# A change to a kernel

A Trainium2 kernel in raw Bass. Each change is traced through the code before it is run; then its result is given, and at the end why.

## The inputs

The reference program's inputs, by name, type and shape:

~~~text
L0_attn_x: float32 [4, 512, 256]
L0_attn_W_xproj: float32 [96, 256]
L0_attn_W_dt: float32 [256, 64]
L0_attn_b_dt: float32 [256]
L0_attn_A_log: float32 [256, 16]
L0_attn_D_param: float32 [256]
L0_ffn_gate_w: float32 [16, 256]
L0_ffn_expert_gate_up: float32 [16, 352, 256]
L0_ffn_expert_down: float32 [16, 256, 176]
L0_ffn_shared_gate_up: float32 [1408, 256]
L0_ffn_shared_down: float32 [256, 704]
L0_ffn_shared_gate_vec: float32 [1, 256]
L1_attn_in_proj_w: float32 [1344, 256]
L1_attn_conv_w: float32 [768, 4]
L1_attn_conv_b: float32 [768]
L1_attn_dt_bias: float32 [64]
L1_attn_A_log: float32 [64]
L1_attn_D: float32 [64]
L1_attn_norm_w: float32 [512]
L1_attn_out_proj_w: float32 [256, 512]
L1_ffn_gate_w: float32 [16, 256]
L1_ffn_w1: bfloat16 [16, 176, 256]
L1_ffn_w2: bfloat16 [16, 256, 176]
L1_ffn_w3: bfloat16 [16, 176, 256]
L1_ffn_sw1: bfloat16 [352, 256]
L1_ffn_sw2: bfloat16 [256, 352]
L1_ffn_sw3: bfloat16 [352, 256]
~~~

## The kernel

This version passes the check below. Parts that the changes do not touch are left out, as marked.

~~~python
from contextlib import ExitStack
import numpy as np
import concourse.bass as bass
from concourse import mybir
F32 = mybir.dt.float32
BF16 = mybir.dt.bfloat16
F16 = mybir.dt.float16
I32 = mybir.dt.int32
U32 = mybir.dt.uint32
ALU = mybir.AluOpType
ACT = mybir.ActivationFunctionType
X = mybir.AxisListType.X
P = 128
NB, L, D = 4, 512, 256
T = NB * L
TT = T // P
KD = D // P
# ... lines 18 to 37 left out
    def done(self, ins):
        ins.then_inc(self.sem, 1)
        self.n += 1
        return self.now
# ... lines 42 to 53 left out
def _program(nc, a, out, ctx):
    def sem(name):
        return ctx.enter_context(nc.semaphore(name))
    def sb(name, shape, dt=F32, at=ctx):
        return at.enter_context(nc.sbuf_tensor(name, shape, dt))
    bank = ctx.enter_context(nc.psum_tensor("bank", [P, 8, 512], F32))
    ident = sb("ident", [P, P])
    ones = sb("ones", [P, P])
    before = sb("before", [P, P])
# ... lines 63 to 90 left out
    vec, sca, poo = Tally(sem("vec")), Tally(sem("sca")), Tally(sem("poo"))
# ... lines 92 to 159 left out
    def layernorm_tensor(pe, l, xn):
# ... lines 161 to 163 left out
        for g in range(KD * TT // 4):
# ... lines 165 to 168 left out
            for j in range(4):
                last = nc.tensor.transpose(bank[:, g % 4, j * P:(j + 1) * P], xn[:, 4 * q + j, k * P:(k + 1) * P], ident[:, :])
# ... lines 171 to 175 left out
    def clear_sums(sp):
        sp.wait_ge(consts_ready, 1)
        for to in (sum1_d, sum0_d[1]):
            sp.dma_start(to.rearrange("(t p) d -> p t d", p=P), yo[:, 0:1, :].to_broadcast([P, TT + 1, D])).then_inc(cleared, 16)
# ... lines 180 to 216 left out
    def route_by_token_tensor(pe, l, m):
        s = ly[l]
        pe.wait_ge(s.logits, 2)
        for j in range(4):
            last = nc.tensor.transpose(bank[:, 6, j * P:(j + 1) * P], m["wide"][:, j * P:(j + 1) * P], ident[:, :])
# ... lines 222 to 244 left out
    def route_scores_vector(v, l, nr, m):
# ... lines 246 to 251 left out
        if l == 0:
            vec.done(nc.vector.tensor_reduce(m["mx"], logits[:, :, 0:E], X, ALU.max))
            v.wait_ge(vec.sem, vec.now)
            nc.vector.tensor_tensor(score, logits[:, :, 0:E], m["mx"].unsqueeze(2).to_broadcast([P, TT, E]),
# ... lines 256 to 278 left out
    def route_mask_vector(v, l, K, m):
# ... lines 280 to 282 left out
        vec.done(nc.vector.tensor_tensor(score, score, m["mx"].unsqueeze(2).to_broadcast([P, TT, E]), ALU.mult))
        flat = chosen.rearrange("p t k e -> p (t k) e")
        vec.done(nc.vector.tensor_tensor(flat, m["idx"].rearrange("p t k -> p (t k)").unsqueeze(2).to_broadcast([P, TT * K, E]),
                                         iota[:, None, 0:E].to_broadcast([P, TT * K, E]), ALU.is_equal))
# ... lines 287 to 291 left out
    def route_count_vector(v, l, m):
# ... lines 293 to 300 left out
        vec.done(nc.vector.tensor_tensor(m["cmp"], incl[:, :, TT - 1:TT].to_broadcast([P, E, E]),
                                         iota128[:, None, :].to_broadcast([P, E, E]), ALU.is_gt))
# ... lines 303 to 309 left out
    def route_tiles_vector(v, l, m):
# ... lines 311 to 313 left out
        vec.done(nc.vector.tensor_tensor(m["q_cmp"], m["tile_end"].unsqueeze(1).to_broadcast([P, NT, E]),
                                         iota[:, 0:NT, None].to_broadcast([P, NT, E]), ALU.is_le))
        vec.done(nc.vector.scalar_tensor_tensor(pos, m["ntile"].unsqueeze(2).to_broadcast([P, E, TT]), float(P), pos,
# ... lines 317 to 339 left out
    def route_rows_vector(v, l, K, m, n0, n1):
        v.wait_ge(vec.sem, vec.now)
        n = n1 - n0
        vec.done(nc.vector.tensor_tensor(m["row_1h"][:, n0:n1, :], m["row_f"][:, n0:n1].unsqueeze(2).to_broadcast([P, n, P]),
                                         iota[:, None, :].to_broadcast([P, n, P]), ALU.is_equal))
    def route_tile_rows_vector(v, l, K, m, n0, n1):
# ... lines 346 to 348 left out
        vec.done(nc.vector.tensor_tensor(m["tile_1h"][:, n0:n1, :], m["tile_f"][:, n0:n1].unsqueeze(2).to_broadcast([P, n, NT]),
                                         iota[:, None, 0:NT].to_broadcast([P, n, NT]), ALU.is_equal))
    def route_token_rows_vector(v, l, K, m, t0, t1):
# ... lines 352 to 355 left out
        last = nc.vector.tensor_tensor(by_token, by_token, token_id[:, t0:t1, None].to_broadcast([P, t1 - t0, K * NT]), ALU.mult)
# ... lines 357 to 370 left out
    def route_vector(v, l, K, nr, m):
# ... lines 372 to 377 left out
        if l == 0:
            vec.done(nc.vector.tensor_reduce(m["mx"], logits[:, :, 0:E], X, ALU.max))
            v.wait_ge(vec.sem, vec.now)
            nc.vector.tensor_tensor(score, logits[:, :, 0:E], m["mx"].unsqueeze(2).to_broadcast([P, TT, E]),
# ... lines 382 to 400 left out
        vec.done(nc.vector.tensor_tensor(score, score, m["mx"].unsqueeze(2).to_broadcast([P, TT, E]), ALU.mult))
        chosen = m["chosen"]
        flat = chosen.rearrange("p t k e -> p (t k) e")
        vec.done(nc.vector.tensor_tensor(flat, idx.rearrange("p t k -> p (t k)").unsqueeze(2).to_broadcast([P, TT * K, E]),
                                         iota[:, None, 0:E].to_broadcast([P, TT * K, E]), ALU.is_equal))
# ... lines 406 to 417 left out
        vec.done(nc.vector.tensor_tensor(m["cmp"], incl[:, :, TT - 1:TT].to_broadcast([P, E, E]),
                                         iota128[:, None, :].to_broadcast([P, E, E]), ALU.is_gt))
# ... lines 420 to 426 left out
        vec.done(nc.vector.tensor_tensor(m["q_cmp"], m["tile_end"].unsqueeze(1).to_broadcast([P, NT, E]),
                                         iota[:, 0:NT, None].to_broadcast([P, NT, E]), ALU.is_le))
        v.wait_ge(vec.sem, vec.now)
        vec.done(nc.vector.tensor_reduce(m["q_sum"], m["q_cmp"], X, ALU.add))
        vec.done(nc.vector.scalar_tensor_tensor(pos, m["ntile"].unsqueeze(2).to_broadcast([P, E, TT]), float(P), pos,
# ... lines 432 to 452 left out
        vec.done(nc.vector.tensor_tensor(m["row_1h"], m["row_f"].unsqueeze(2).to_broadcast([P, n, P]),
                                         iota[:, None, :].to_broadcast([P, n, P]), ALU.is_equal))
        vec.done(nc.vector.tensor_tensor(m["tile_1h"], m["tile_f"].unsqueeze(2).to_broadcast([P, n, NT]),
                                         iota[:, None, 0:NT].to_broadcast([P, n, NT]), ALU.is_equal))
        v.wait_ge(vec.sem, vec.now)
        by_token = m["tile_1h"].rearrange("p (t k) q -> p t (k q)", k=K)
        nc.vector.tensor_tensor(by_token, by_token,
                                token_id[:, :, None].to_broadcast([P, TT, K * NT]), ALU.mult).then_inc(s.onehots, 1)
# ... lines 461 to 467 left out
        at = [0]
# ... lines 469 to 605 left out
    with ExitStack() as c0:
# ... lines 607 to 637 left out
        after = M0 + m0["words"]
# ... lines 639 to 672 left out
        def side_scalar(act, n):
# ... lines 674 to 676 left out
            elif n >= 2 * NB:
                c, hf = divmod(n - 2 * NB, 2)
                at = slice(c * 512, (c + 1) * 512)
# ... lines 680 to 683 left out
        def side_vector(v, n):
            if NB <= n < 2 * NB:
                at = slice((n - NB) * 512, (n - NB + 1) * 512)
# ... lines 687 to 698 left out
            elif n >= 2 * NB:
                c, hf = divmod(n - 2 * NB, 2)
                at = slice(c * 512, (c + 1) * 512)
# ... lines 702 to 738 left out
        def phase0_scalar(act):
# ... lines 740 to 755 left out
            for bp in range(2):
                for hf in range(2):
                    at = slice(bp * LB, (bp + 1) * LB)
                    nc.scalar.activation(dx[:, hf, at], dx[:, hf, at], ACT.Ln, bias=1.0).then_inc(z_log, 1)
        def phase0_vector(v):
# ... lines 761 to 804 left out
            for j in range(4):
                bp, hf = divmod(j, 2)
                at = slice(bp * LB, (bp + 1) * LB)
# ... lines 808 to 819 left out
        def unit_views(u):
            n, bp, hf = u // 4, u // 2 % 2, u % 2
            return n, hf, slice(bp * LB, (bp + 1) * LB)
# ... lines 823 to 826 left out
        def rows_product(pe, row, first, pair, full):
            bp = pair % 2
            for f in range(2):
                at = slice(bp * LB + f * 512, bp * LB + f * 512 + 512)
                last = nc.tensor.matmul(bank[:, first + f, :], pick[:, row:row + 1].to_broadcast([96, P]), parts[:, at],
                                        start=True, stop=True)
            last.then_inc(full, 1)
# ... lines 834 to 841 left out
        def x_transposes(pe, q):
# ... lines 843 to 845 left out
            for k in range(KD):
                last = nc.tensor.transpose(bank[:, XB, k * P:(k + 1) * P], xg[:, q % 5, k * P:(k + 1) * P], ident[:, :])
# ... lines 848 to 854 left out
        def hid_transposes(pe, q):
# ... lines 856 to 858 left out
            for h in range(2):
                last = nc.tensor.transpose(bank[0:FH, HY, h * P:(h + 1) * P], hid[:, q % 2, h * FH:(h + 1) * FH], ident[:, :])
# ... lines 861 to 1006 left out
        def sums0_load(sp):
            for k in range(2):
                sp.wait_ge(s.added[k], 16 * (NT0 // 2))
            for b in range(NB):
                rows = slice(4 * b, 4 * b + 4)
                for to, src in zip((odd_sum, x0), sum0_d[::-1]):
                    sp.dma_start(to[:, rows, :], src[b * L:(b + 1) * L, :].rearrange("(t p) d -> p t d", p=P)).then_inc(x_back[b], 16)
        def scan_out_tensor(pe):
            pe.wait_ge(s.y_ready, NT0)
            for t in range(TT):
# ... lines 1017 to 1022 left out
                nc.tensor.matmul(bank[:, XB + t % 4, 0:D], ident[:, :], odd_sum[:, t, :], start=True, stop=False)
                for hf in range(2):
                    last = nc.tensor.matmul(bank[:, XB + t % 4, hf * P:(hf + 1) * P], y[:, t // 8, hf, t % 8 * P:(t % 8 + 1) * P], ident[:, :],
# ... lines 1026 to 1032 left out
                nc.vector.tensor_tensor(x0[:, t, :], bank[:, XB + t % 4, 0:D], x0[:, t, :], ALU.add).then_inc(yT_free, 1)
                if t:
                    v.wait_ge(yT_free, t)
                    vec.done(nc.vector.bn_stats(stats[:, t - 1, :], x0[:, t - 1, :]))
            v.wait_ge(yT_free, TT)
            vec.done(nc.vector.bn_stats(stats[:, TT - 1, :], x0[:, TT - 1, :]))
    HEADS, HD, NS, C1, Q = 64, 8, 128, 768, 64
    DI = HEADS * HD
    NEVER = -1e38
    G1 = DI // P
    HP = HEADS // 2
    CH = L // Q
    PAIRS = CH // 2
    WF, WR = KD * 2 * FI + 2 * D, 3
    with ExitStack() as c1a, ExitStack() as c1:
        q1 = ly[1]
        w_in = sb("w_in", [P, KD, DI + C1], F32, c1)
        w_dt1 = sb("w_dt1", [P, KD, 2, HP], F32, c1)
        w_out = sb("w_out", [P, G1, D], F32, c1)
        norm_w = sb("norm_w", [P, G1], F32, c1)
        d_head = sb("d_head", [P, G1], F32, c1)
        conv_w = sb("conv_w", [P, C1 // P, 4], F32, c1)
        conv_b = sb("conv_b", [P, C1 // P], F32, c1)
        dt_b = sb("dt_b", [P, 2], F32, c1)
        a1 = sb("a1", [P, 2], F32, c1)
        SEG = Q + 24 + 6
        seg_l = sb("seg_l", [SEG, 2, G1, P], BF16, c1)
# ... lines 1060 to 1067 stand in the diff
        l1_c = areaD[:, 1024:2048].rearrange("p (k h t) -> p k h t", k=CH, h=2)
        e1 = areaD[:, 2048:3072].rearrange("p (h t) -> p h t", h=2)
        cT = areaD[:, 3072:4096].rearrange("p (h t) -> p h t", h=2)
        rest1 = areaD[:, 4096:5120].rearrange("p (h t) -> p h t", h=2)
        cp3 = areaD[:, 5120:6656].bitcast(BF16).rearrange("p (r k h t) -> p r k h t", r=3, k=CH, h=2)
        dtT, l1 = (z.rearrange("p k h t -> p h k t") for z in (dtT_c, l1_c))
        mm = areaD[:, 0:2048].rearrange("p (g c) -> p g c", g=4)
        hg = areaD[:, 2048:4096].rearrange("p (g t) -> p g t", g=G1)
        ex = areaD[:, 6144:7168].rearrange("p (r c) -> p r c", r=2)
        area1 = sb("area1", [P, 11776], F32, c1a)
        xn_tok1 = area1[:, 0:TT * D].rearrange("p (t d) -> p t d", t=TT)
        m1 = route_memory(area1[:, TT * D:], 1, K1, E)
        assert TT * D + m1["words"] + TT * E <= 11776
        m1["combine"] = area1[:, 11776 - TT * E:].rearrange("p (t e) -> p t e", e=E)
        F1 = -(-SI1 // P)
        wr1 = sb("wr1", [P, KD, WR_ROWS], F32, c1a)
        sg1 = sb("sg1", [P, KD, F1 * P], F32, c1a)
        su1 = sb("su1", [P, KD, F1 * P], F32, c1a)
        sd1 = sb("sd1", [P, F1, D], F32, c1a)
        shT1 = area1[:, 0:2 * F1 * 512].rearrange("p (f t) -> p f t", t=512)
        th1 = sb("th1", [P, 2, 512], F32, c1a)
        restart = sb("restart", [P, L], F32, c1a)
        c1a.close()
        cv = sb("cv", [P, 2, L], F32, c1)
        tb = sb("tb", [P, 2, L], F32, c1)
        xb = sb("xb", [P, 2, G1, L], F32, c1)
        xB = sb("xB", [P, 2, CH, 2, Q], F32, c1)
        xC = sb("xC", [P, 2, L], F32, c1)
        gz_odd = sb("gz_odd", [P, G1, L], F32, c1)
        gz = (areaD[:, 4096:6144].rearrange("p (g t) -> p g t", g=G1), gz_odd)
        sq = sb("sq", [P, G1, P], F32, c1)
        sq_sum = sb("sq_sum", [P, P], F32, c1)
        ob = sb("ob", [P, PAIRS, D + 2], F32, c1)
# ... lines 1101 to 1107 stand in the diff
                                                                areaD[:, 4096:5120], areaD[:, 5120:6144])]
        rs = sb("rs", [P, 4, PAIRS], F32, c1)
        def hk(z):
            return z.rearrange("p h (k t) -> p h k t", t=Q)
        cp_d = nc.dram_tensor("cp_d", (3, CH, NB * HP, 2 * Q), BF16).ap()
        dec_d = nc.dram_tensor("dec_d", (NB, CH, HP, 2), F32).ap()
        heads_d = [nc.dram_tensor(n, (HP, 2), F32).ap() for n in ("dt_b_d", "a_log_d")]
        heads_in, w_dt_ready, w_ssd, a_ready, consts1 = (sem(n) for n in ("heads_in", "w_dt_ready", "w_ssd", "a_ready", "consts1"))
        w_heads = sem("w_heads")
        dt_pe, dt_act, dt_dve = sem("dt_pe"), sem("dt_act"), sem("dt_dve")
        DT_TAKEN, DT_LOG, DT_E, DT_EXP = 2, 3, 4, 5
        DT_SUM, CP_READY, DT_W, W_READY = 1, 2, 3, 4
        heads_stored, dw_taken = sem("heads_stored"), sem("dw_taken")
        conv_sum, conv_tanh, conv_out, gate_th = (sem(n) for n in ("conv_sum", "conv_tanh", "conv_out", "gate_th"))
        xt_full, xt_used, st_full, s_ready, yo_full, m_ready, m_used = (
            sem(n) for n in ("xt_full", "xt_used", "st_full", "s_ready", "yo_full", "m_ready", "m_used"))
        y_tok, yt_full, y_read, hg_ready, sq_ready, ssq_in, ssq_out, x_done = (
            sem(n) for n in ("y_tok", "yt_full", "y_read", "hg_ready", "sq_ready", "ssq_in", "ssq_out", "x_done"))
        sq_summed = sem("sq_summed")
        crow_in = [sem(f"crow_in{k}") for k in range(2)]
        dec_in = [sem(f"dec_in{k}") for k in range(2)]
        ring_full = [sem(f"ring_full{k}") for k in range(2)]
        ring_free = [sem(f"ring_free{k}") for k in range(2)]
# ... lines 1131 to 1136 stand in the diff
        PARTS = 3 * (NT1 + 1)
        PIECES = [(0, "proj", n) for n in range(NPROJ)]
        for n in range(CHUNKS + 1):
            b, step = divmod(n, CH)
            if n < CHUNKS:
                PIECES.append((b, "gb", step))
            for g in range(G1):
                if n < CHUNKS:
                    PIECES.append((b, "seg", step, g))
                if b + 1 < NB and (step * G1 + g) % 3 == 1 and (step * G1 + g) // 3 < NPROJ:
                    PIECES.append((b + 1, "proj", (step * G1 + g) // 3))
            if n % 2 == 0 and n > 2:
                PIECES.append(((n - 4) // 2 // PAIRS, "out", (n - 4) // 2 % PAIRS))
        PIECES.append((NB - 1, "out", PAIRS - 1))
        AT = {name: n for n, name in enumerate(PIECES)}
        def make(pe, *name):
            k, n = AT[name] % 2, AT[name] // 2
            if n:
                pe.wait_ge(ring_free[k], n)
            return bank[:, k, :], ring_full[k]
        def take(eng, *name):
            k, n = AT[name] % 2, AT[name] // 2
            eng.wait_ge(ring_full[k], n + 1)
            return bank[:, k, :], ring_free[k]
        def taken(eng, *name):
            k, n = AT[name] % 2, AT[name] // 2
            eng.wait_ge(ring_free[k], n + 1)
        def state_of(eng, b, chunk):
            eng.wait_ge(s_ready, b * (CH - 1) + chunk)
        def group(b, step, g):
            return (b * CH + step) * G1 + g
        def proj_at(n, g, late):
            b, step = divmod(n, CH)
# ... lines 1170 to 1179 left out
        def expert_tensor(pe, n):
            q, part = divmod(n, 3)
            if part == 0 and q < NT1:
# ... lines 1183 to 1186 left out
                for k in range(KD):
                    last = nc.tensor.transpose(bank[:, eb, k * P:(k + 1) * P], xg[:, q % 4, k * P:(k + 1) * P], ident[:, :])
                last.then_inc(q1.xT_full, 1)
            if part == 1 and 1 <= q <= NT1:
                eb = EB + (q - 1) % 2
                pe.wait_ge(q1.hid_ready, q)
                for h in range(2):
                    last = nc.tensor.transpose(bank[0:FH, eb, h * P:(h + 1) * P], hid[:, (q - 1) % 2, h * FH:(h + 1) * FH], ident[:, :])
# ... lines 1195 to 1229 left out
        def expert_vector(v, n):
            q, part = divmod(n, 3)
            if part == 0 and 1 <= q <= NT1:
                par, eb = (q - 1) % 2, EB + (q - 1) % 2
                v.wait_ge(q1.tanh_ready, q)
                vec.done(nc.vector.scalar_tensor_tensor(act_t[:, par, :], act_t[:, par, :], 1.0, bank[:, eb, 0:FI], ALU.add, ALU.mult))
                v.wait_ge(vec.sem, vec.now)
                nc.vector.scalar_tensor_tensor(hid[:, par, :], act_t[:, par, :], 0.5, bank[:, eb, FI:2 * FI], ALU.mult, ALU.mult).then_inc(q1.hid_ready, 1)
# ... lines 1238 to 1241 left out
                if q >= WR:
                    sp.wait_ge(q1.y_full, q - WR + 1)
                for k in range(KD):
                    sp.dma_start(wgu_of(q, k), gu1_f[bass.ds(e, 1), k * P:(k + 1) * P, :].rearrange("e p f -> (e p) f")).then_inc(w_in_slot[q % WR], 16)
                sp.dma_start(wst[0:FH, q % WR, KD * 2 * FI:].rearrange("p (h d) -> p h d", h=2),
                             down1_f[bass.ds(e, 1), :, :].rearrange("e (h f) d -> f (e h) d", h=2)).then_inc(w_in_slot[q % WR], 16)
        def experts1_pool(pool):
            pool.wait_ge(q1.xn_stored, 32)
            for q in range(NT1 + 3):
                if q < NT1:
                    if q >= 4:
                        pool.wait_ge(q1.xT_ready, q - 3)
                    nc.gpsimd.indirect_dma_start(xg[:, q % 4, :], None, xn_d[1],
                                                 bass.IndirectOffsetOnAxis(ap=token_i[:, q:q + 1], axis=0)).then_inc(q1.gathered[q % 4], 16)
                if q >= 3:
                    scatter_add1(pool, q - 3)
        def scatter_add1(pool, q):
            pool.wait_ge(q1.y_ready, q + 1)
            if q:
                pool.wait_ge(q1.added[0], 16 * q)
            nc.gpsimd.indirect_dma_start(sum1_d, bass.IndirectOffsetOnAxis(ap=to_i[:, q:q + 1], axis=0),
                                         yo[:, q % 4, :], None, compute_op=ALU.add).then_inc(q1.added[0], 16)
        def scan1_constants(pool):
            sel = seg_l[:, :, :, :].rearrange("p s g (h t) -> p (s g) h t", t=Q)
            rows = slice(Q, SEG)
            poo.done(nc.gpsimd.memset(seg_l[:, :, :, :], 0.0))
# ... lines 1268 to 1274 stand in the diff
            poo.done(nc.gpsimd.affine_select(out=sel[0:Q], in_=sel[0:Q], compare_op=ALU.not_equal, fill=1.0,
                                             base=0, pattern=[[0, 4 * G1], [-1, Q]], channel_multiplier=1))
            by_group = crow[Q:Q + 24, :, :, :].rearrange("p s (g j) t -> p (s g) j t", j=8)
            for part in range(3):
                poo.done(nc.gpsimd.affine_select(out=by_group, in_=by_group, compare_op=ALU.not_equal, fill=-1.0,
                                                 base=-part * 8, pattern=[[0, 2 * G1], [-1, 8], [0, Q]], channel_multiplier=1))
                poo.done(nc.gpsimd.affine_select(out=sel[rows], in_=sel[rows], compare_op=ALU.not_equal, fill=1.0,
                                                 base=-(24 + 2 * part), pattern=[[0, 2 * G1], [-1, 2], [0, Q]], channel_multiplier=1))
                pool.wait_ge(poo.sem, poo.now)
            pool.sem_inc(consts1, 1)
            pool.sem_inc(consts1, 1)
        def dt_weights_pool(pool):
            poo.done(nc.gpsimd.memset(restart[:, :], 1.0))
            pool.wait_ge(poo.sem, poo.now)
            nc.gpsimd.memset(restart[:, :].rearrange("p (k t) -> p k t", t=Q)[:, :, 0:1], 0.0).then_inc(consts1, 1)
            pool.wait_ge(heads_in, 16 * 5)
            by_head = w_dt_raw.rearrange("p k (h q j u) -> p k u q h j", h=2, j=4, u=2)
            for k in range(KD):
                for u in range(2):
                    last = nc.gpsimd.tensor_copy(w_dt1[:, k, u, :].rearrange("p (g h j) -> p g h j", h=2, j=4), by_head[:, k, u, 0:4, :, :])
                    last.then_inc(w_dt_ready, 1)
        W_SSD = 16 * 6
        def head_weights(sp):
            sp.wait_ge(q1.xn_rows, 1)
            sp.dma_start(w_dt_raw, a["w_dt1"].rearrange("(k p) n -> p k n", p=P)).then_inc(heads_in, 16)
            for to, src in zip(heads_d, (a["dt_b1"], a["a_log1"])):
                for h in range(2):
                    sp.dma_start(to.rearrange("(q h j) u -> q h j u", h=2, j=4)[:, h, :, :],
                                 src[0:HP, :].rearrange("(q j u) h -> q j u h", j=4, u=2)[:, :, :, h], allow_slow_non_contiguous=True).then_inc(heads_in, 16)
        def scan1_weights(sp):
            sp.wait_ge(heads_in, 16 * 5)
            for b in range(NB):
                sp.dma_start(dt_b[b * HP:(b + 1) * HP, :], heads_d[0]).then_inc(w_heads, 16)
                sp.dma_start(a1[b * HP:(b + 1) * HP, :], heads_d[1]).then_inc(w_heads, 16)
            for to, src in ((w_in[:, :, :], a["w_in1"].rearrange("(k p) n -> p k n", p=P)),
# ... lines 1310 to 1312 left out
                sp.dma_start(to, src).then_inc(w_ssd, 16)
# ... lines 1314 to 1317 left out
        def dt_tensor(pe, hf):
# ... lines 1319 to 1321 left out
            for k in range(KD):
                for b in range(NB):
                    last = nc.tensor.matmul(bank[b * HP:(b + 1) * HP, 7, :], w_dt1[:, k, hf, :], xnT[:, k, b * L:(b + 1) * L],
# ... lines 1325 to 1356 left out
        def dt_sum_vector(v):
# ... lines 1358 to 1366 left out
            for hf in range(2):
                by_chunk = hk(cT)[:, hf]
                last = nc.vector.tensor_tensor(l1[:, hf, :, :], by_chunk[:, :, Q - 1:Q].to_broadcast([P, CH, Q]), by_chunk, ALU.subtract)
# ... lines 1370 to 1453 left out
        def dw_tensor(pe):
            pe.wait_ge(dt_dve, DT_W)
            for n, src in enumerate((dtT_c, l1_c)):
                for kk in range(CH):
                    last = nc.tensor.transpose(bank[:, 2 * n + kk // 4, (kk % 4) * P:(kk % 4 + 1) * P],
                                               src[:, kk, :, :].rearrange("p h t -> p (h t)"), ident[:, :])
                    if kk % 4 == 3:
                        last.then_inc(dt_pe, 1)
            for t in range(PAIRS):
                for hf in range(2):
                    last = nc.tensor.transpose(bank[:, 4 + t // 2, ((t % 2) * 2 + hf) * P:((t % 2) * 2 + hf + 1) * P],
                                               e1[:, hf, t * P:(t + 1) * P], ident[:, :])
# ... lines 1466 to 1482 left out
        def heads_out_sync(sp):
# ... lines 1484 to 1487 left out
            for b in range(NB):
                for hf in range(2):
                    sp.dma_start(dec_d[b].rearrange("k n h -> n k h")[:, :, hf], e1[b * HP:(b + 1) * HP, hf, Q - 1::Q],
# ... lines 1491 to 1493 left out
        def scan1_sync(sp):
            def heads_of(b):
                if b > 1:
                    state_of(sp, b - 1, 0)
                sp.dma_start(dec[:, b % 2, :, :].rearrange("p k h -> p (k h)"),
                             dec_d[b:b + 1].rearrange("b k n h -> b (k n h)").to_broadcast([P, CH * HEADS])).then_inc(dec_in[b % 2], 16)
            def crow_of(n):
                b, kk = divmod(n, CH)
                if n > 1:
                    sp.wait_ge(m_ready, group(b, kk, 0) - G1 + 1)
                for r in range(3):
                    of_b = cp_d[r, kk, b * HP:(b + 1) * HP, :]
                    sp.dma_start(seg_l[Q + 8 * r:Q + 8 * r + 8, kk % 2, :, :], of_b.rearrange("(g j) x -> j g x", j=8)).then_inc(crow_in[kk % 2], 16)
                    sp.dma_start(crow[Q + 24 + 2 * r:Q + 26 + 2 * r, kk % 2, :, :],
                                 of_b.rearrange("n (h t) -> h n t", h=2)).then_inc(crow_in[kk % 2], 16)
# ... lines 1509 to 1517 left out
            for n in range(CHUNKS + 1):
                b, step = divmod(n, CH)
                for g in range(G1):
                    for m in parts_at(n, g):
                        expert_sync(sp, m)
                    if g == 1 and 0 < n < CHUNKS - 1:
# ... lines 1524 to 1535 left out
        def scan1_tensor(pe):
# ... lines 1537 to 1540 left out
            def output(b, t):
                o, full = make(pe, b, "out", t)
                pe.wait_ge(sq_summed, b * PAIRS + t + 1)
                for g in range(G1):
                    nc.tensor.matmul(o[:, 0:D], hg[:, g, t * P:(t + 1) * P], w_out[:, g, :], start=(g == 0), stop=(g == G1 - 1))
                nc.tensor.matmul(o[:, D:D + 2], sq_sum[:, :], ones[:, 0:2], start=True, stop=True).then_inc(full, 1)
            def segment(b, step, g):
                if g == 0:
                    n = b * CH + step
                    pe.wait_ge(crow_in[step % 2], 96 * (n // 2 + 1))
                o, full = make(pe, b, "seg", step, g)
                nc.tensor.matmul(o[:, :], seg_l[:, step % 2, g, :], crow[:, step % 2, 8 * g:8 * g + 8, :].rearrange("p j t -> p (j t)"),
                                 start=True, stop=True).then_inc(full, 1)
            def project(b, m):
                o, full = make(pe, b, "proj", m)
                col = DI + CONV_ORDER[m] * P if m < 6 else (m - 6) * P
                for k in range(KD):
                    last = nc.tensor.matmul(o, w_in[:, k, col:col + P], xnT[:, k, b * L:(b + 1) * L], start=(k == 0), stop=(k == KD - 1))
                last.then_inc(full, 1)
            for m in range(NPROJ):
                project(0, m)
                for part in parts_of(m):
                    expert_tensor(pe, part)
            for n in range(CHUNKS + 1):
                b, step = divmod(n, CH)
                ob, old = divmod(n - 1, CH)
                par = b % 2
                at = slice(step * Q, (step + 1) * Q)
                if n < CHUNKS:
                    if step == 0:
                        pe.wait_ge(conv_out, b * 6 + 6)
# ... lines 1572 to 1578 stand in the diff
                        for hf in range(2):
                            last = nc.tensor.matmul(bank[hf * Q:hf * Q + Q, XT, g * Q:(g + 1) * Q], xb[:, par, g, at],
                                                    ident[:, :].rearrange("p (n h d) -> p n h d", h=2, d=HD)[:, :, hf, :], start=True, stop=True)
                    last.then_inc(xt_full, 1)
# ... lines 1583 to 1590 stand in the diff
                    if n:
                        if g == 0 and old % 2 == 0 and ob * PAIRS + old // 2:
                            pe.wait_ge(y_read, ob * PAIRS + old // 2)
                        pe.wait_ge(m_ready, group(ob, old, g) + 1)
                        at_t = g * P + (old % 2) * Q
                        for u in range(2):
                            for c in range(4):
                                j = 2 * c + u
                                window = xq[:, old % 2, 4 * g + c, :, :, :].rearrange("p z h d -> p (z h d)")[:, u * 16:u * 16 + 32]
                                last = nc.tensor.matmul(bank[32 * c:32 * c + 32, YB, at_t:at_t + Q], window, mm[:, g, j * Q:(j + 1) * Q],
                                                        start=(old % 2 == 0 and g == 0 and u == 0), stop=False)
                        last.then_inc(m_used, 1)
                    m = proj_at(n, g, 0)
                    if m is not None:
                        project(b + 1, m)
                    for part in parts_at(n, g):
                        expert_tensor(pe, part)
                if n % 2 == 0 and n:
                    pair = (n - 2) // 2
                    pe.wait_ge(y_tok, pair + 1)
                    half = slice(0, P) if pair % PAIRS else slice(Q, P)
                    for g in range(G1):
                        last = nc.tensor.matmul(bank[:, YB, g * P + half.start:(g + 1) * P], ys[half, g * P:(g + 1) * P], ident[half, half],
                                                start=False, stop=(g == G1 - 1))
                    last.then_inc(yt_full, 1)
# ... lines 1616 to 1625 stand in the diff
            act.wait_ge(w_ssd, W_SSD)
            act.wait_ge(dt_dve, W_READY)
            act.wait_ge(heads_stored, HEADS_STORED)
            def tanh_of(b, n):
                act.wait_ge(conv_sum, b * 6 + n + 1)
                nc.scalar.activation(tb[:, n % 2, :], cv[:, n % 2, :], ACT.Tanh).then_inc(conv_tanh, 1)
            def squares(b, t):
                act.wait_ge(hg_ready, b * PAIRS + t + 1)
                nc.scalar.activation(sq[:, :, :], hg[:, :, t * P:(t + 1) * P], ACT.Square).then_inc(sq_ready, 1)
            def output(b, t):
                o, free = take(act, b, "out", t)
                if b:
                    act.wait_ge(x_done, b * PAIRS)
                nc.scalar.activation(ob[:, t, :], o[:, 0:D + 2], ACT.Copy).then_inc(free, 1)
            def norm(b):
                act.wait_ge(ssq_in, b + 1)
                sca.done(nc.scalar.activation(rs[:, 1, :], rs[:, 0, :], ACT.Ln))
                act.wait_ge(sca.sem, sca.now)
                nc.scalar.activation(rs[:, 2, :], rs[:, 1, :], ACT.Exp, scale=-0.5).then_inc(ssq_out, 1)
            def projected(b, m):
                o, free = take(act, b, "proj", m)
                if m < 6:
                    j = CONV_ORDER[m]
                    if b * 6 + m >= 2:
                        act.wait_ge(conv_out, b * 6 + m - 1)
                    nc.scalar.activation(xpad[:, m % 2, 3:], o, ACT.Copy)
# ... lines 1652 to 1667 left out
            for n in range(CHUNKS + 1):
                b, step = divmod(n, CH)
                if n < CHUNKS:
                    o, free = take(act, b, "gb", step)
                    if step != 1 and n:
                        state_of(act, b, max(step - 1, 0))
                    nc.scalar.activation(gb[:, step % 2, :], o[:, 0:Q + P], ACT.Copy).then_inc(free, 1)
                if n % 2 == 0 and n > 2:
                    squares((n - 4) // 2 // PAIRS, (n - 4) // 2 % PAIRS)
                for g in range(G1):
                    if n < CHUNKS:
# ... lines 1679 to 1688 left out
                    if n < CHUNKS and n > CH and step == 3 and g == 1:
# ... lines 1690 to 1705 left out
        def scan1_vector(v):
# ... lines 1707 to 1712 left out
            def silu_of(b, n):
# ... lines 1714 to 1719 left out
                else:
                    to = xb[:, b % 2, j, :] if j < G1 else xC[:, b % 2, :]
                    last = nc.vector.scalar_tensor_tensor(to, tb[:, n % 2, :], 1.0, cv[:, n % 2, :], ALU.add, ALU.mult)
                last.then_inc(conv_out, 1)
            def products(b, step, g):
                taken(v, b, "seg", step, g)
                if b * CH + step:
                    v.wait_ge(m_used, group(b, step, g) - G1 + 1)
                nc.vector.tensor_tensor(mm[:, g, :].rearrange("p (j t) -> p j t", t=Q), ex[:, g % 2, :].rearrange("p (j t) -> p j t", t=Q),
                                        gb[:, step % 2, 0:Q].unsqueeze(1).to_broadcast([P, 8, Q]), ALU.mult).then_inc(m_ready, 1)
            def gated(b, t):
                at = slice(t * P, (t + 1) * P)
                v.wait_ge(yt_full, b * PAIRS + t + 1)
                for g in range(G1):
                    last = nc.vector.scalar_tensor_tensor(hg[:, g, at], xb[:, b % 2, g, at], d_head[:, g:g + 1], bank[:, YB, g * P:(g + 1) * P],
                                                          ALU.mult, ALU.add)
                last.then_inc(y_read, 1)
            def gate(b, t):
                at = slice(t * P, (t + 1) * P)
# ... lines 1739 to 1746 left out
            def mean_square(b):
                taken(v, b, "out", PAIRS - 1)
                nc.vector.tensor_scalar(rs[:, 0, :], ob[:, :, D], 1.0 / DI, EPS, ALU.mult, ALU.add).then_inc(ssq_in, 1)
# ... lines 1750 to 1763 left out
                nc.vector.tensor_tensor(xs, xs, rows1[b], ALU.add).then_inc(q1.y_sum, 1)
            def convolve(b, m):
                j = CONV_ORDER[m]
                taken(v, b, "proj", m)
                for i in range(3):
                    last = nc.vector.scalar_tensor_tensor(cv[:, m % 2, :], xpad[:, m % 2, i:i + L], conv_w[:, j, i:i + 1],
                                                          cv[:, m % 2, :], ALU.mult, ALU.add)
                    if i < 2:
                        step_done(last)
                last.then_inc(conv_sum, 1)
            def gate_silu(b, g):
                o, free = take(v, b, "proj", 6 + g)
                v.wait_ge(gate_th, b * G1 + g + 1)
                nc.vector.scalar_tensor_tensor(gz[b % 2][:, g, :], tb[:, g % 2, :], 1.0, o, ALU.add, ALU.mult).then_inc(free, 1)
            for m in range(NPROJ):
                if 0 < m <= 6:
                    silu_of(0, m - 1)
                if m < 6:
                    convolve(0, m)
                else:
                    gate_silu(0, m - 6)
                for part in parts_of(m):
                    expert_vector(v, part)
            for n in range(CHUNKS + 1):
                b, step = divmod(n, CH)
                ob_, old = divmod(n - 1, CH)
# ... lines 1790 to 1796 stand in the diff
                if n % 2 and n > 1:
                    gated((n - 3) // 2 // PAIRS, (n - 3) // 2 % PAIRS)
                m = proj_at(n, 0, 1)
                if m is not None and m >= 6:
                    gate_silu(b + 1, m - 6)
                if n < CHUNKS:
                    v.wait_ge(xt_full, n + 1)
                    for z in range(2):
# ... lines 1805 to 1811 stand in the diff
                    taken(v, b, "gb", step)
                for g in range(G1):
                    for part in parts_at(n, g):
                        expert_vector(v, part)
                    if n < CHUNKS:
                        products(b, step, g)
                    m = proj_at(n, g, 3)
                    if m is not None and m < 6:
                        silu_of(b + 1, m)
                    m = proj_at(n, g, 1)
                    if m is not None and m < 6:
                        convolve(b + 1, m)
                    if m is not None and m >= 6 and g:
                        gate_silu(b + 1, m - 6)
                    if g == 2 and n % 2 == 0 and n > 2:
                        sum_squares((n - 4) // 2 // PAIRS, (n - 4) // 2 % PAIRS)
                    if n < CHUNKS and n > CH and step == 3 and g == 0:
                        mean_square(b - 1)
                    if n < CHUNKS and n > CH and step == 3 and g == 3:
                        add_scan1(b - 1)
# ... lines 1832 to 1850 stand in the diff
            gate(NB - 1, PAIRS - 1)
            add_experts(0)
            sum_squares(NB - 1, PAIRS - 1)
            add_experts(1)
            mean_square(NB - 1)
            add_experts(2)
            add_scan1(NB - 1)
            add_experts(NB - 1)
        def constants(pool):
            def credit(semaphore, n):
                pool.sem_inc(semaphore, n)
            for q in ly:
                credit(q.sh_free, 2)
            for l in range(2):
                credit(ly[l].sh_pfree, SH_BANKS[l])
            poo.done(nc.gpsimd.memset(ident[:, :], 0.0))
            poo.done(nc.gpsimd.memset(ones[:, :], 1.0))
            poo.done(nc.gpsimd.memset(not_first[:, :, :], 1.0))
            poo.done(nc.gpsimd.memset(yo[:, 0, :], 0.0))
            poo.done(nc.gpsimd.memset(pick[:, :], 0.0))
            pool.wait_ge(poo.sem, poo.now)
            poo.done(nc.gpsimd.affine_select(out=ident[:, :], in_=ident[:, :], compare_op=ALU.not_equal, fill=1.0,
                                             base=0, pattern=[[-1, P]], channel_multiplier=1))
            poo.done(nc.gpsimd.affine_select(out=before[:, :], in_=ones[:, :], compare_op=ALU.is_gt, fill=0.0,
                                             base=0, pattern=[[1, P]], channel_multiplier=-1))
            poo.done(nc.gpsimd.memset(not_first[:, :, 0:1], 0.0))
            for part in range(3):
                poo.done(nc.gpsimd.affine_select(out=pick[:, 0:2 * N0], in_=pick[:, 0:2 * N0], compare_op=ALU.not_equal, fill=1.0,
                                                 base=-part * 2 * N0, pattern=[[-1, 2 * N0]], channel_multiplier=1))
                pool.wait_ge(poo.sem, poo.now)
            poo.done(nc.gpsimd.iota(iota[:, :], [[1, P]], base=0, channel_multiplier=0, allow_small_or_imprecise_dtypes=True))
            poo.done(nc.gpsimd.iota(iota128[:, :], [[P, E]], base=0, channel_multiplier=0, allow_small_or_imprecise_dtypes=True))
            poo.done(nc.gpsimd.iota(past_end[:, :], [[0, 1]], base=T + 1, channel_multiplier=1, allow_small_or_imprecise_dtypes=True))
            poo.done(nc.gpsimd.iota(token_id[:, :], [[P, TT]], base=1, channel_multiplier=1, allow_small_or_imprecise_dtypes=True))
            pool.wait_ge(poo.sem, poo.now)
# ... lines 1886 to 1895 left out
        def load0_sync(sp):
# ... lines 1897 to 1908 left out
            full = SI0 // P
            sp.dma_start(sd0[:, 0:full, :], a["sdown0"][0:full * P, :].rearrange("(f p) d -> p f d", p=P)).then_inc(s.w_shared, 16)
            sp.dma_start(sd0[0:SI0 - full * P, full, :], a["sdown0"][full * P:, :]).then_inc(s.w_shared, 16)
# ... lines 1912 to 1929 left out
        def load1_pool(pool):
# ... lines 1931 to 1934 left out
            full = SI1 // P
            pool.dma_start(sd1[:, 0:full, :], a["sdown1"][0:full * P, :].rearrange("(f p) d -> p f d", p=P)).then_inc(q1.w_shared, 16)
            pool.dma_start(sd1[0:SI1 - full * P, full, :], a["sdown1"][full * P:, :]).then_inc(q1.w_shared, 16)
# ... lines 1938 to 1999 left out
def kernel(**inputs):
# ... lines 2001 to 2008 left out
    DI, HEADS = 512, 64
# ... lines 2010 to 2013 left out
    arrays = dict(
# ... lines 2015 to 2023 left out
        w_in1=last_first(proj[:-HEADS]),
        w_dt1=last_first(np.repeat(by_half(proj[-HEADS:])[:, None], 3, axis=1).reshape(6 * 32, D)),
        w_out1=last_first(g["L1_attn_out_proj_w"]), norm_w=columns(g["L1_attn_norm_w"]),
        d_head=columns(np.repeat(g["L1_attn_D"], DI // HEADS)),
# ... lines 2028 to 2038 left out
~~~

## The check

Each version is built for the chip and then run in the instruction-level simulator with its race detector on. The run must end, and the outputs must be finite and agree with the reference within bounds. A version can fail by a data race, a semaphore race, a deadlock, NaN or inf, wrong values, a read of memory that it has not written, or a refusal by the build. The simulator fills memory that was never written with NaN and refuses most reads of bytes that still belong to an earlier tile.

## Change 1, to the kernel above

~~~diff
--- before.py
+++ after.py
@@ -1060,8 +1060,8 @@
         xpad = sb("xpad", [P, 2, 3 + L], F32, c1)
         crow = sb("crow", [SEG, 2, HP, Q], BF16, c1)
         xq = sb("xq", [P, 2, HP // 2, 3, 2, HD], F32, c1)
-        xd = sb("xd", [P, 2, HP, 2, HD], F32, c1)
-        w_dt_raw = xd[:, :, :, :, :].rearrange("p a n h d -> p (a n h d)")[:, 0:KD * 6 * HP].rearrange("p (k n) -> p k n", k=KD)
+        xd = sb("xd", [P, 2, HP, HD], F32, c1)
+        w_dt_raw = xd[:, :, :, :].rearrange("p a n d -> p (a n d)")[:, 0:KD * 6 * HP].rearrange("p (k n) -> p k n", k=KD)
         wst = sb("wst", [P, WR, WF], F32, c1)
         areaD = sb("areaD1", [P, 7168], F32, c1)
         dtT_c = areaD[:, 0:1024].rearrange("p (k h t) -> p k h t", k=CH, h=2)
@@ -1101,7 +1101,7 @@
         dw = sb("dw", [P, 2, CH, NB, HP], F32, c1)
         ecn = sb("ecn", [P, PAIRS, NB, HP, 2], F32, c1)
         dec = sb("dec", [P, 2, CH, HEADS], F32, c1)
-        S = sb("S", [P, DI], F32, c1)
+        S = sb("S", [P, 2, DI], F32, c1)
         gb = sb("gb", [P, 2, Q + P], F32, c1)
         ys = sb("ys", [P, DI], F32, c1)
         rows1 = [z.rearrange("p (t d) -> p t d", d=D) for z in (xb[:, 0, 0:2, :].rearrange("p g t -> p (g t)"), xb[:, 0, 2:4, :].rearrange("p g t -> p (g t)"),
@@ -1131,6 +1131,8 @@
         w_in_slot = [sem(f"w_in_slot{k}") for k in range(WR)]
         rows_in = [sem(f"rows_in{b}") for b in range(NB)]
         ST, XT, CS, YB, EB = 2, 5, 3, 4, 6
+        SH = HP * HD
+        st_sum = bank[:, ST:CS + 1, 0:SH].rearrange("p h (n d) -> p h n d", d=HD)
         CONV_ORDER = (4, 5, 0, 1, 2, 3)
         NPROJ = len(CONV_ORDER) + G1
         CHUNKS = NB * CH
@@ -1268,7 +1270,6 @@
             poo.done(nc.gpsimd.memset(crow[0:Q + 24, :, :, :], 0.0))
             poo.done(nc.gpsimd.memset(xpad[:, :, 0:3], 0.0))
             poo.done(nc.gpsimd.memset(xq[:, :, :, :, :, :], 0.0))
-            poo.done(nc.gpsimd.memset(xd[:, :, :, :, :], 0.0))
             pool.wait_ge(poo.sem, poo.now)
             poo.done(nc.gpsimd.affine_select(out=crow[0:Q, :, :, :], in_=crow[0:Q, :, :, :], compare_op=ALU.is_ge, fill=NEVER,
                                              base=0, pattern=[[0, 2 * HP], [1, Q]], channel_multiplier=-1))
@@ -1572,7 +1573,7 @@
                     o, full = make(pe, b, "gb", step)
                     both_b = xB[:, par, step, :, :].rearrange("p r t -> p (r t)")
                     nc.tensor.matmul(o[:, 0:Q], both_b, xC[:, par, at], start=True, stop=True)
-                    nc.tensor.matmul(o[:, Q:Q + P], both_b, ident[:, :], start=True, stop=True).then_inc(full, 1)
+                    nc.tensor.transpose(o[:, Q:Q + P], both_b, ident[:, :]).then_inc(full, 1)
                     if n:
                         pe.wait_ge(xt_used, n)
                     for g in range(G1):
@@ -1583,8 +1584,15 @@
                 if n < CHUNKS and step:
                     taken(pe, b, "gb", old)
                     pe.wait_ge(xt_used, n)
-                    nc.tensor.matmul(bank[:, ST, :], gb[:, old % 2, Q:Q + P], xd[:, old % 2, :, :, :].rearrange("p n h d -> p (n h d)"),
-                                     start=True, stop=True).then_inc(st_full, 1)
+                    if n > 1:
+                        pe.wait_ge(y_tok, n // 2)
+                    if step > 1:
+                        state_of(pe, b, old)
+                    for hf, to in enumerate((ST, CS)):
+                        r = slice(hf * Q, (hf + 1) * Q)
+                        last = nc.tensor.matmul(bank[:, to, 0:SH], gb[r, old % 2, Q:Q + P], xd[r, old % 2, :, :].rearrange("p n d -> p (n d)"),
+                                                start=True, stop=True)
+                    last.then_inc(st_full, 1)
                 for g in range(G1):
                     if n < CHUNKS:
                         segment(b, step, g)
@@ -1616,10 +1624,12 @@
                 if n % 2 == 0 and n > 2:
                     pair = (n - 4) // 2
                     output(pair // PAIRS, pair % PAIRS)
-                if n < CHUNKS and step:
+                if n < CHUNKS and step % 2:
                     state_of(pe, b, step)
-                    r = (step % 2) * Q
-                    nc.tensor.matmul(bank[r:r + Q, CS, :], xC[:, par, at], S[:, :], start=True, stop=True).then_inc(yo_full, 1)
+                    for kk in range(max(step - 1, 1), step + 1):
+                        r = (kk % 2) * Q
+                        last = nc.tensor.matmul(bank[r:r + Q, CS, :], xC[:, par, kk * Q:(kk + 1) * Q], S[:, kk % 2, :], start=True, stop=True)
+                    last.then_inc(yo_full, 1)
             output(NB - 1, PAIRS - 1)
         def scan1_scalar(act):
             act.wait_ge(consts1, 2)
@@ -1790,7 +1800,7 @@
                 if n % 2 == 0 and n:
                     t = (n - 2) // 2 % PAIRS
                     half = slice(0, P) if t else slice(Q, P)
-                    v.wait_ge(yo_full, ob_ * (CH - 1) + old)
+                    v.wait_ge(yo_full, ob_ * PAIRS + t + 1)
                     nc.vector.tensor_tensor(ys[half, :].rearrange("p (h d) -> p h d", d=HD), bank[half, CS, :].rearrange("p (h d) -> p h d", d=HD),
                                             ecn[half, t, ob_, :, :].rearrange("p n h -> p (n h)").unsqueeze(2).to_broadcast([half.stop - half.start, HEADS, HD]),
                                             ALU.mult).then_inc(y_tok, 1)
@@ -1805,7 +1815,7 @@
                         for hf in range(2):
                             r = slice(hf * Q, (hf + 1) * Q)
                             x_half = bank[r, XT, 0:HP * HD].rearrange("p (a u d) -> p a u d", u=2, d=HD)
-                            to = (xq[r, step % 2, :, 0:3:2, hf, :], xd[r, step % 2, :, hf, :].rearrange("p (a u) d -> p a u d", u=2))[z]
+                            to = (xq[r, step % 2, :, 0:3:2, hf, :], xd[r, step % 2, :, :].rearrange("p (a u) d -> p a u d", u=2))[z]
                             last = nc.vector.tensor_tensor(to, x_half, dw[r, z, step, b, :].rearrange("p (a u) -> p a u", u=2).unsqueeze(3)
                                                            .to_broadcast([Q, HP // 2, 2, HD]), ALU.mult)
                     last.then_inc(xt_used, 1)
@@ -1832,19 +1842,20 @@
                     if g == 1 and n < CHUNKS and step > 1:
                         if step == 2:
                             v.wait_ge(dec_in[b % 2], 16 * (b // 2 + 1))
-                        v.wait_ge(yo_full, b * (CH - 1) + old)
+                        v.wait_ge(yo_full, b * PAIRS + step // 2)
                         state_of(v, b, old)
-                        s3 = S[:, :].rearrange("p (h d) -> p h d", d=HD)
-                        decayed = vec.done(nc.vector.tensor_tensor(s3, s3, dec[:, b % 2, old, :].unsqueeze(2).to_broadcast([P, HEADS, HD]), ALU.mult))
+                        s_new, s_old = (S[:, k % 2, :].rearrange("p (h d) -> p h d", d=HD) for k in (step, old))
+                        decayed = vec.done(nc.vector.tensor_tensor(s_new, s_old, dec[:, b % 2, old, :].unsqueeze(2).to_broadcast([P, HEADS, HD]), ALU.mult))
                     if g == 2 and n < CHUNKS and step:
                         v.wait_ge(st_full, b * (CH - 1) + old + 1)
+                        s_sum = S[:, step % 2, :].rearrange("p (n h d) -> p h n d", h=2, d=HD)
                         if step > 1:
                             v.wait_ge(vec.sem, decayed)
-                            nc.vector.tensor_tensor(S[:, :], S[:, :], bank[:, ST, :], ALU.add).then_inc(s_ready, 1)
+                            nc.vector.tensor_tensor(s_sum, s_sum, st_sum, ALU.add).then_inc(s_ready, 1)
                         else:
                             if b:
-                                v.wait_ge(yo_full, b * (CH - 1))
-                            nc.vector.tensor_copy(S[:, :], bank[:, ST, :]).then_inc(s_ready, 1)
+                                v.wait_ge(yo_full, b * PAIRS)
+                            nc.vector.tensor_copy(s_sum, st_sum).then_inc(s_ready, 1)
                 if n % 2 and n > 1:
                     gate((n - 3) // 2 // PAIRS, (n - 3) // 2 % PAIRS)
             gated(NB - 1, PAIRS - 1)
~~~

### Trace

1. The diff, hunk by hunk.
- Hunk 1: `xd` shrinks from [P,2,32,2,8] to [P,2,32,8]; `w_dt_raw` views it.
- Hunk 2: `S` doubles to [P,2,512].
- Hunk 3: `SH` = 256; `st_sum` views columns 0:256 of banks ST = 2 and CS = 3.
- Hunk 4: the memset of `xd` goes.
- Hunk 5: the identity matmul into the "gb" ring bank becomes a transpose.
- Hunk 6: the state product becomes two row-half matmuls into banks 2 and 3, with waits on `y_tok` and `s_ready`.
- Hunk 7: the C·S products run at odd steps only, one `yo_full` increment per pair.
- Hunk 8: the `ys` wait on `yo_full` is recounted.
- Hunk 9: the `xd` write loses its `hf` axis.
- Hunk 10: decay goes from slot `old % 2` to slot `step % 2` of `S`; add and copy read `st_sum`; `yo_full` waits are recounted.

2. Space and `w_dt_raw`. `xd` loses 2048 bytes per partition and `S` gains 2048, so the total stands. The view needs KD·6·HP = 384 floats and `xd` holds 512. It fits.

3. Removed memset. Is unwritten `xd` read? Vector writes `xd[r, step % 2, :, :]` for hf = 0 (partitions 0:64) and hf = 1 (64:128), all 256 columns. The matmul at n reads slot `old % 2` after `pe.wait_ge(xt_used, n)`, met by chunk n−1's last write. Every byte read has a writer. The memset also overwrote `w_dt_raw`. Now the first overwrite is vector's, after `xt_full`. Where PE waits for `w_dt_ready` is left out; the dt results that `dw` depends on need those Pool copies. The block's `pool.wait_ge(poo.sem, poo.now)` uses the running tally and stays. Slot reuse at n+1 follows `xt_full` n+2, raised by a PE matmul issued after the reader, and the Trainium skill (TensorE) states that matmuls complete in program order.

4. Transpose. `both_b` is [128, 2·64] fp32; its transpose equals `both_b.T @ ident`. Output and input are fp32, as in the other transposes. It shares the ring bank with a `start=True, stop=True` matmul on other columns; nothing accumulates there, so cleared bits do no harm.

5. Row-half matmuls. `gb[r, …, Q:Q+P]` is [64,128] and `xd[r, …]` is [64,256], both starting at partition 0 or 64; output is [128,256]. `both_b` carries r = 2 copies of 64 tokens, so both partition halves of `gb` index tokens. The two row tiles write banks 2 and 3, which keeps them off one bank, as the Trainium skill (PSUM) requires. The old product gave column (n h d) the sum over half h only, because the other half was zero. Now bank 2+h, column (n d), holds the same sum, and `s_sum` "p (n h d) -> p h n d" matches `st_sum` [P,2,32,8]. Each vector instruction has one PSUM input. The layout is preserved.

6. Counts. `s_ready` rises at steps 1..7, so the value b·7+step means S(step) is done. `yo_full` rises at steps 1, 3, 5, 7, four per batch. `y_tok` rises at n = 2, 4, …, 32, reaching n/2.

7. Bank 3 now has two uses: state product ST(n) at the top of PE's trip, C·S at the end of odd trips.
- ST(n) against the `ys` read of bank 3. n = 1: no reader yet. n = 2: `y_tok` ≥ 1 is the `ys` at vector's n = 2, which reads CS(1). n = 3: ≥ 1, and no C·S ran at n = 2. n = 4: ≥ 2, covering CS(3). n = 8 has step 0 and no ST. n = 9: ≥ 4, the `ys` at n = 8 covering CS(7). n = 31: ≥ 15, covering CS(29). Each overwrite follows its reader.
- ST(n) against vector's read of ST(n−1): `state_of(pe, b, old)` for step > 1. For n = 9 the earlier read is at n = 7, and PE already passed `state_of(pe, 0, 7)` before CS(7).
- CS(n) against vector's read of ST(n): `state_of(pe, b, step)` waits for exactly that add or copy.
- CS(n) against the previous `ys`: ST(n) waited for `y_tok` ≥ n//2 earlier in the same stream.
- `ys` at n even waits for `yo_full` ≥ ob_·4+t+1. n = 2: 1, CS(1), partitions 64:128 only, and `half` = slice(Q, P). n = 8: ob_ = 0, t = 3, value 4, CS(7). n = 10: ob_ = 1, t = 0, value 5, CS(9). n = 32: 16, the final count. These all name the right product.

8. Values of C·S. At step 3, kk = 2 writes rows 0:64 from `S[:, 0]` and kk = 3 rows 64:128 from `S[:, 1]`. S(2) sits in slot 0 until step 4. At step 1 only kk = 1 runs. Both use `start=True` in different quadrants of bank 3, so stale bits from ST do not add in. `xC` columns kk·64 replace `at` correctly.

9. Slots of `S`. Decay at step s writes slot s%2, which holds S(s−2), and waits for `yo_full` ≥ b·4 + s//2.
- s = 2: ≥ 1; slot 0 was last read by the previous batch's CS(7), count b·4.
- s = 3: overwrites S(1), read by CS(1), count b·4+1; wait 1.
- s = 4: overwrites S(2), read by CS(3), count 2; wait 2.
- s = 5: S(3), CS(3), count 2; wait 2.
- s = 7: S(5), CS(5), count 3; wait 3.
- Copy at step 1 of batch b overwrites S(7), read by CS(7); wait b·4.
The source slot is ready through `state_of(v, b, old)`. Slot 0 is first written at n = 2, before any read. Vector's own read of S(s−2) in decay(s−1) precedes `decayed`, which the add at s−1 waited for. The two SBUF inputs both start at partition 0.

10. Deadlock? PE at ST(n), n even, needs `ys(n)`, the first printed work of vector's trip n. That needs CS(n−1), issued at the end of PE's trip n−1, which needs vector's add at g == 2 of trip n−1, which needs ST(n−1). All of these lie earlier. PE raises `xt_full` n+1 before ST(n). Vector finishes trip n−1 with `gate`, whose inner lines are left out; PE's `yt_full` for that pair came at trip n−1 or before. At n odd, `y_tok` ≥ (n−1)/2 was raised a trip earlier. Decay at s = 2 and s = 4 waits for CS(s−1), from PE's previous trip. No cycle appears in the printed lines.

11. Semaphore waits. Each of `yo_full`, `y_tok`, `s_ready`, `st_full` has a single incrementing engine. `st_full` and `yo_full` ride on the last of two matmuls; in-order completion covers the first. ScalarE's overwrite of `gb` keeps `state_of(act, b, max(step - 1, 0))`, which follows `st_full` for the reader; those counts are unchanged. Whether `dw_tensor`'s earlier use of banks 2 and 3 is drained rests on lines left out; both banks were already used in this phase.

12. Weighing. No fault follows from the printed lines. The riskiest new access is the matmul into `bank[:, CS, 0:SH]`, on a bank that vector reads for `ys` and for `st_sum`; `pe.wait_ge(y_tok, n // 2)` and `state_of(pe, b, old)` close it. Remaining risks, in order: a race on bank 3 or on `xd` against `w_dt_raw` through omitted lines, then a build refusal of the two-bank `st_sum` operand or the transpose. The version is expected to pass.

Verdict before the run: it passes the check (chance of passing: 80 in 100).

### Result

The version passed the check. It also gave the right result on a Trainium2 chip.

## Why change 1 passed

A near version failed with a data race:

~~~text
PsumBankConflict: PSUM bank conflict (core 0): DVE READ(bank) and the earlier PE WRITE(bank) both use PSUM bank 5, partitions 0-31, and nothing orders them: the earlier instruction is PE instruction #1442 and engine DVE is only synchronized with PE instructions through #1440.
Prior Instruction I-12948 :  PE Matmult out=[dt.float32@bank_set+2560:[[4096, 128], [1, 256]]] in=[dt.float32@xd_set+32768:[[512, 64], [1, 256]], dt.float32@gb_set+24640:[[384, 64], [1, 128]]] start_tensor_calc=True stop_tensor_calc=True tile_size=(64, 128) tile_position=(64, 0)  update:S[st_full]++1
[cut]
~~~

From that version to this one (the hunks that bear on the fault; one other is left out):

~~~diff
--- before.py
+++ after.py
@@ -1132,6 +1132,6 @@
         rows_in = [sem(f"rows_in{b}") for b in range(NB)]
         ST, XT, CS, YB, EB = 2, 5, 3, 4, 6
-        XT_COL = HP * HD
-        st_sum = bank[:, ST:ST + 6, :].rearrange("p (a b) c -> p a b c", b=XT - ST)[:, :, 0, 0:XT_COL].rearrange("p h (n d) -> p h n d", d=HD)
+        SH = HP * HD
+        st_sum = bank[:, ST:CS + 1, 0:SH].rearrange("p h (n d) -> p h n d", d=HD)
         CONV_ORDER = (4, 5, 0, 1, 2, 3)
         NPROJ = len(CONV_ORDER) + G1
@@ -1585,9 +1585,11 @@
                     taken(pe, b, "gb", old)
                     pe.wait_ge(xt_used, n)
+                    if n > 1:
+                        pe.wait_ge(y_tok, n // 2)
                     if step > 1:
                         state_of(pe, b, old)
-                    for hf, to in enumerate((ST, XT)):
+                    for hf, to in enumerate((ST, CS)):
                         r = slice(hf * Q, (hf + 1) * Q)
-                        last = nc.tensor.matmul(bank[:, to, 0:XT_COL], gb[r, old % 2, Q:Q + P], xd[r, old % 2, :, :].rearrange("p n d -> p (n d)"),
+                        last = nc.tensor.matmul(bank[:, to, 0:SH], gb[r, old % 2, Q:Q + P], xd[r, old % 2, :, :].rearrange("p n d -> p (n d)"),
                                                 start=True, stop=True)
                     last.then_inc(st_full, 1)
@@ -1813,5 +1815,5 @@
                         for hf in range(2):
                             r = slice(hf * Q, (hf + 1) * Q)
-                            x_half = bank[r, XT, XT_COL:2 * XT_COL].rearrange("p (a u d) -> p a u d", u=2, d=HD)
+                            x_half = bank[r, XT, 0:HP * HD].rearrange("p (a u d) -> p a u d", u=2, d=HD)
                             to = (xq[r, step % 2, :, 0:3:2, hf, :], xd[r, step % 2, :, :].rearrange("p (a u) d -> p a u d", u=2))[z]
                             last = nc.vector.tensor_tensor(to, x_half, dw[r, z, step, b, :].rearrange("p (a u) -> p a u", u=2).unsqueeze(3)
~~~

With no wait or drain between its two matmuls, the split state product needs a second PSUM bank, because the Trainium skill's "PSUM — Partial Sum Buffer" bars two row tiles from one bank at the same time. Any bank chosen also has a VectorE reader, and the same page says two engines collide per bank × quadrant even on disjoint columns.

The near version chose `XT`: `enumerate((ST, XT))` wrote `bank[:, to, 0:XT_COL]` while `x_half` read `XT_COL:2 * XT_COL`. The message names that write: I-12948, offset 2560 = 5·512, bank 5, tile position (64, 0), so hf = 1, raising `st_full`. The message is cut before it names the DVE read; of the two printed reads of bank 5, `st_sum` waits for `st_full`, which this write raises, so `x_half` remains. It waits for `xt_full` n + 1, raised just before the state matmuls, while PE's waits on VectorE, `xt_used` n and `state_of(pe, b, old)`, reach only the previous chunk. PE #1440 against #1442 fits two matmuls after the last synchronized one.

This version chooses `CS`, bank 3, whose VectorE readers are `ys` and `st_sum`. `pe.wait_ge(y_tok, n // 2)` holds the write until the last `ys` read is done: 1 at n = 2 and 3, 4 at n = 9, 15 at n = 31. `state_of(pe, b, old)` covers the previous `st_sum` read for step > 1 (at step 1 the wait before the C·S write of step 7 has covered it), and `state_of(pe, b, step)` holds the C·S write until `st_sum` is read. Bank 5 is left to `xt_full` and `xt_used`. This version without the `y_tok` wait is not run.

The trace in hindsight. Step 7 decided it: each write to bank 3 was matched with the wait that follows its reader, and step 12 named that write as the riskiest access. Step 3 (the order of the `xd` overwrite against `w_dt_raw`), step 10 (`gate`) and step 11 (`dw_tensor` on banks 2 and 3) rested on left-out lines. The result settles them for the check: no race was reported, the run ended, and the build accepted the transpose and the two-bank `st_sum` operand. The chip run gave the right result, which supports the layout match of step 5, whose two copies of the tokens in `both_b` are also written in left-out lines.

To carry over. When a matmul output is moved into a PSUM bank that VectorE or ScalarE also reads, list every reader of that bank and find a wait on each side of the new write; disjoint columns of the same bank × quadrant give no separation.
